# SBUF placement of the iota constants and the bias-column scratch in a four-block attention and expert-FFN kernel with hand-written semaphores

A Trainium2 kernel in raw Bass, reviewed for correctness before it was run.

## The reference

~~~python
import numpy as np
import jax
import jax.numpy as jnp
def _softmax(x, axis=-1):
    return jax.nn.softmax(x, axis=axis)
def _gelu(x):
    return jax.nn.gelu(x, approximate=True)
def _silu(x):
    return jax.nn.silu(x)
def _sigmoid(x):
    return jax.nn.sigmoid(x)
def _layernorm(x, axis=-1, eps=1e-05):
    m = jnp.mean(x, axis=axis, keepdims=True)
    v = jnp.var(x, axis=axis, keepdims=True)
    return (x - m) / jnp.sqrt(v + eps)
def _scatter_add(tgt, idx, src, axis=0):
    return tgt.at[idx].add(src)
def _segment_sum(src, seg, n):
    return jax.ops.segment_sum(src, seg, n)
kernel_name = 'mk_hybrid_d1_jaxref_r8_787530'
def setup_inputs(seed: int=0):
    np.random.seed(seed)
    _w = jnp.asarray
    def _L0_attn_a_setup():
        import jax, jax.numpy as jnp
        import numpy as np
        HEADS = 16
        DIM_HEAD = 64
        key = jax.random.key(seed)
        k1, k2, k3, k4 = jax.random.split(key, 4)
        B, T, D = (4, 128, 128)
        x = jax.random.normal(k1, (B, T, D), dtype=jnp.float32)
        w_qkv = jax.random.normal(k2, (3 * HEADS * DIM_HEAD, D), dtype=jnp.float32) * (1.0 / np.sqrt(D))
        w_out = jax.random.normal(k3, (D, HEADS * DIM_HEAD), dtype=jnp.float32) * (1.0 / np.sqrt(HEADS * DIM_HEAD))
        rel_bias = jax.random.normal(k4, (2 * 128 - 1, HEADS), dtype=jnp.float32) * 0.02
        return {'x': x, 'w_qkv': w_qkv, 'w_out': w_out, 'rel_bias': rel_bias}
    _L0_attn_a_in = _L0_attn_a_setup()
    def _L0_attn_b_setup():
        import jax, jax.numpy as jnp
        import numpy as np
        B, T, C = (64, 32, 128)
        N_HEAD, HEAD_SIZE, KV_RANK = (16, 64, 128)
        BLOCK_SIZE = 32
        key = jax.random.key(seed)
        ks = jax.random.split(key, 5)
        HD = N_HEAD * HEAD_SIZE
        def init(k, shape):
            fan_in = shape[0]
            bound = 1.0 / np.sqrt(fan_in)
            return jax.random.uniform(k, shape, jnp.float32, -bound, bound)
        return {'x': jax.random.normal(ks[0], (B, T, C), jnp.float32), 'w_kv_down': init(ks[1], (C, KV_RANK)), 'w_kv_up': init(ks[2], (KV_RANK, 2 * HD)), 'w_q': init(ks[3], (C, HD)), 'w_out': init(ks[4], (HD, C))}
    _L0_attn_b_in = _L0_attn_b_setup()
    def _L0_ffn_setup():
        import jax, jax.numpy as jnp
        import numpy as np
        B, S, D, F, E = (4, 256, 128, 512, 8)
        LN_EPS = 1e-05
        key = jax.random.key(seed)
        ks = jax.random.split(key, 6)
        sc = 0.02
        return {'x': jax.random.normal(ks[0], (B, S, D), dtype=jnp.float32), 'Wr': jax.random.normal(ks[1], (D, E), dtype=jnp.float32) * sc, 'br': jnp.zeros((E,), jnp.float32), 'ln_g': jnp.ones((D,), jnp.float32), 'ln_b': jnp.zeros((D,), jnp.float32), 'W1': jax.random.normal(ks[2], (E, D, F), dtype=jnp.float32) * sc, 'b1': jnp.zeros((E, F), jnp.float32), 'W2': jax.random.normal(ks[3], (E, F, D), dtype=jnp.float32) * sc, 'b2': jnp.zeros((E, D), jnp.float32)}
    _L0_ffn_in = _L0_ffn_setup()
    _d = {'L0_attn_a_x': _L0_attn_a_in['x'], 'L0_attn_a_w_qkv': _L0_attn_a_in['w_qkv'], 'L0_attn_a_w_out': _L0_attn_a_in['w_out'], 'L0_attn_a_rel_bias': _L0_attn_a_in['rel_bias'], 'L0_attn_b_w_kv_down': _L0_attn_b_in['w_kv_down'], 'L0_attn_b_w_kv_up': _L0_attn_b_in['w_kv_up'], 'L0_attn_b_w_q': _L0_attn_b_in['w_q'], 'L0_attn_b_w_out': _L0_attn_b_in['w_out'], 'L0_ffn_Wr': _L0_ffn_in['Wr'], 'L0_ffn_br': _L0_ffn_in['br'], 'L0_ffn_ln_g': _L0_ffn_in['ln_g'], 'L0_ffn_ln_b': _L0_ffn_in['ln_b'], 'L0_ffn_W1': _L0_ffn_in['W1'], 'L0_ffn_b1': _L0_ffn_in['b1'], 'L0_ffn_W2': _L0_ffn_in['W2'], 'L0_ffn_b2': _L0_ffn_in['b2']}
    _x0 = _d['L0_attn_a_x']
    _d['L0_attn_a_x'] = jax.random.normal(jax.random.fold_in(jax.random.key(seed), 1), (8, 256, 128), dtype=_x0.dtype)
    del _x0
    return _d
def reference(L0_attn_a_x, L0_attn_a_w_qkv, L0_attn_a_w_out, L0_attn_a_rel_bias, L0_attn_b_w_kv_down, L0_attn_b_w_kv_up, L0_attn_b_w_q, L0_attn_b_w_out, L0_ffn_Wr, L0_ffn_br, L0_ffn_ln_g, L0_ffn_ln_b, L0_ffn_W1, L0_ffn_b1, L0_ffn_W2, L0_ffn_b2):
    def _L0_attn_a_ref(x, w_qkv, w_out, rel_bias):
        import jax, jax.numpy as jnp
        import numpy as np
        HEADS = 16
        DIM_HEAD = 64
        b, t, _ = x.shape
        h, dh = (HEADS, DIM_HEAD)
        scale = dh ** (-0.5)
        qkv = x @ w_qkv.T
        qkv = qkv.reshape(b, t, dh, 3, h).transpose(3, 0, 4, 1, 2)
        q, k, v = (qkv[0], qkv[1], qkv[2])
        scores = jnp.einsum('bhid,bhjd->bhij', q, k) * scale
        rel = jnp.arange(t)[None, :] - jnp.arange(t)[:, None] + (t - 1)
        bias = rel_bias[rel]
        scores = scores + bias.transpose(2, 0, 1)[None]
        attn = jax.nn.softmax(scores, axis=-1)
        out = jnp.einsum('bhij,bhjd->bhid', attn, v)
        out = out.transpose(0, 2, 1, 3).reshape(b, t, h * dh)
        return out @ w_out.T
    def _L0_attn_b_ref(x, w_kv_down, w_kv_up, w_q, w_out):
        import jax, jax.numpy as jnp
        import numpy as np
        B, T, C = (64, 32, 128)
        N_HEAD, HEAD_SIZE, KV_RANK = (16, 64, 128)
        BLOCK_SIZE = 32
        Bx, Tx, Cx = x.shape
        HD = N_HEAD * HEAD_SIZE
        latent_kv = x @ w_kv_down
        kv = latent_kv @ w_kv_up
        k, v = (kv[..., :HD], kv[..., HD:])
        k = k.reshape(Bx, Tx, N_HEAD, HEAD_SIZE)
        v = v.reshape(Bx, Tx, N_HEAD, HEAD_SIZE)
        q = (x @ w_q).reshape(Bx, Tx, N_HEAD, HEAD_SIZE)
        scale = HEAD_SIZE ** (-0.5)
        att = jnp.einsum('bqhd,bkhd->bhqk', q, k) * scale
        causal = jnp.tril(jnp.ones((Tx, Tx), dtype=bool))
        att = jnp.where(causal, att, -jnp.inf)
        att = jax.nn.softmax(att, axis=-1)
        y = jnp.einsum('bhqk,bkhd->bqhd', att, v)
        y = y.reshape(Bx, Tx, HD)
        return y @ w_out
    def _L0_ffn_ref(x, Wr, br, ln_g, ln_b, W1, b1, W2, b2):
        import jax, jax.numpy as jnp
        import numpy as np
        B, S, D, F, E = (4, 256, 128, 512, 8)
        LN_EPS = 1e-05
        tokens_shape = x.shape[:-1]
        xt = x.reshape(-1, x.shape[-1])
        router_logits = xt @ Wr + br
        router_probs = jax.nn.softmax(router_logits, axis=-1)
        gates = jnp.max(router_probs, axis=-1, keepdims=True)
        idx = jnp.argmax(router_probs, axis=-1)
        onehot = jax.nn.one_hot(idx, E, dtype=xt.dtype)
        mu = jnp.mean(xt, axis=-1, keepdims=True)
        var = jnp.mean(jnp.square(xt - mu), axis=-1, keepdims=True)
        xn = (xt - mu) * jax.lax.rsqrt(var + LN_EPS) * ln_g + ln_b
        h = jnp.einsum('te,td,edf->tf', onehot, xn, W1) + b1[idx]
        h = jax.nn.relu(h)
        y = jnp.einsum('te,tf,efd->td', onehot, h, W2) + b2[idx]
        y = y * gates
        return y.reshape(tokens_shape + (y.shape[-1],))
    x = L0_attn_a_x
    x = x + _L0_attn_a_ref(_layernorm(x, axis=-1), L0_attn_a_w_qkv, L0_attn_a_w_out, L0_attn_a_rel_bias)
    x = x + _L0_ffn_ref(_layernorm(x, axis=-1), L0_ffn_Wr, L0_ffn_br, L0_ffn_ln_g, L0_ffn_ln_b, L0_ffn_W1, L0_ffn_b1, L0_ffn_W2, L0_ffn_b2)
    x = x + _L0_attn_b_ref(_layernorm(x, axis=-1), L0_attn_b_w_kv_down, L0_attn_b_w_kv_up, L0_attn_b_w_q, L0_attn_b_w_out)
    x = x + _L0_ffn_ref(_layernorm(x, axis=-1), L0_ffn_Wr, L0_ffn_br, L0_ffn_ln_g, L0_ffn_ln_b, L0_ffn_W1, L0_ffn_b1, L0_ffn_W2, L0_ffn_b2)
    return x
_drawn_inputs = setup_inputs
def setup_inputs(seed=0):
    import zlib
    import numpy as np
    out = dict(_drawn_inputs(seed))
    spreads = {'L0_ffn_br': (0.0, 0.1),
     'L0_ffn_ln_g': (1.0, 0.6),
     'L0_ffn_ln_b': (0.0, 2.0),
     'L0_ffn_b1': (0.0, 0.725),
     'L0_ffn_b2': (0.0, 0.1)}
    factors = {'L0_attn_a_rel_bias': 29.236, 'L0_attn_b_w_q': 8.0}
    for name, (base, spread) in spreads.items():
        noise = np.random.default_rng([zlib.crc32(name.encode()), seed]).standard_normal(out[name].shape)
        drawn = base * np.exp(spread * noise) if base else spread * noise
        out[name] = jnp.asarray(drawn.astype(out[name].dtype))
    for name, factor in factors.items():
        out[name] = (out[name] * factor).astype(out[name].dtype)
    return out
~~~

## The kernel before

This version failed with a data race:

~~~text
RaceCondition: Single-core race (core 0)
WRITE(iota_e) without proper synchronization with prior op WRITE(wqn) that updates d2 to 16, but this WRITE only waited on d2 >= 0. The prior op is SDMA packets on HWDGE queue of Activation (qActDynamicHW) engines 0,1,2,3,4,5,6,7,8,9,10,11,12,13,14,15 (#0 on engine 0).
Prior Instruction I-51 : ACT DMACopy out=[dt.float32@wqn_set+65536:[[1024, 64], [128, 8], [1, 128]]] in=[dt.float32@in_w_qkv_set+128:[[6144, 64], [256, 8], [1, 128]]] queue=qActDynamicHW mode=Copy oob_is_err=True cce_op=AluOpType.bypass single_packet=False ant_dge_precooked=False  update:S[d2]+=16
Current Instruction I-92 :  PL Memset wait:S[c_pool]>=14 out=[dt.float32@iota_e_set:[[8, 128], [1, 1]]] mode=Const constant=1090519040  update:S[c_pool]++1
~~~

~~~python
from contextlib import ExitStack
import numpy as np
import concourse.bass as bass
from concourse import mybir
F32 = mybir.dt.float32
F32R = mybir.dt.float32r
I32 = mybir.dt.int32
ALU = mybir.AluOpType
ACT = mybir.ActivationFunctionType
AX = mybir.AxisListType.X
NT = 16
NB = 8
NC = 8
NE = 8
NS = 23
EPS = 1e-5
BIG = 3.0e38
MASKED = 1.0e30
class Counter:
    def __init__(self, handle, step=1):
        self.handle, self.step, self.n = handle, step, 0
    def up(self, ins):
        ins.then_inc(self.handle, self.step)
        self.n += self.step
        return self, self.n
class Waits:
    def __init__(self):
        self.seen = {}
    def __call__(self, eng, *marks):
        for m in marks:
            if m is None:
                continue
            c, v = m
            key = (eng.engine, c)
            if self.seen.get(key, 0) < v:
                eng.wait_ge(c.handle, v)
                self.seen[key] = v
def build(nc, t):
    pe, dve, act, pool, sp = nc.tensor, nc.vector, nc.scalar, nc.gpsimd, nc.sync
    ctx = ExitStack()
    names = [0]
    def sem(name, step=1):
        return Counter(ctx.enter_context(nc.semaphore(name)), step)
    wait = Waits()
    c_pe, c_dve, c_act, c_pool = sem("c_pe"), sem("c_dve"), sem("c_act"), sem("c_pool")
    def sb(name, shape, dt=F32, scope=None):
        return (scope or ctx).enter_context(nc.sbuf_tensor(name, shape, dt))
    def dma_sem():
        names[0] += 1
        return sem(f"d{names[0]}", 16)
    def load(dst, src, eng=None, after=(), c=None):
        eng = eng or sp
        wait(eng, *after)
        c = c or dma_sem()
        return c.up(eng.dma_start(dst, src))
    ps = [ctx.enter_context(nc.psum_tensor(f"ps{i}", [128, 512], F32)) for i in range(8)]
    PT_, PX = ps[0], ps[7]
    PS = ps[1:4]
    PP = ps[4:6]
    PO = ps[6]
    xs_dram = nc.dram_tensor("xs_scratch", (NS * 128, 128), F32).ap()
    ys_dram = nc.dram_tensor("ys_scratch", (NS * 128, 128), F32).ap()
    x = sb("x", [128, NT, 128])
    w1h, w1l = sb("w1h", [128, NE * 512], F32R), sb("w1l", [128, NE * 512], F32R)
    w2h, w2l = sb("w2h", [128, NE * 512], F32R), sb("w2l", [128, NE * 512], F32R)
    b1s = sb("b1s", [128, 512], F32R)
    b2s = sb("b2s", [128, 128], F32R)
    pid = sb("pid", [128, 1])
    pidi = sb("pidi", [128, 1], I32)
    xn = sb("xn", [128, NT, 128])
    mh, ml = sb("mh", [128, 16 * 128], F32R), sb("ml", [128, 16 * 128], F32R)
    wvh, wvl = sb("wvh", [128, 1024], F32R), sb("wvl", [128, 1024], F32R)
    wo = sb("wo", [128, 8, 128])
    ident = sb("ident", [128, 128])
    tri = sb("tri", [128, 128])
    ones = sb("ones", [128, 128])
    lng, lnb = sb("lng", [128, 128]), sb("lnb", [128, 128])
    brb = sb("brb", [128, NE])
    wr = sb("wr", [128, NE])
    zero = sb("zero", [128, 128])
    half = sb("half", [128, 16])
    stats = sb("stats", [128, 2, 6])
    mv = sb("mv", [128, 2, 2])
    rstd = sb("rstd", [128, 2])
    kdh, kdl = sb("kdh", [128, 128], F32R), sb("kdl", [128, 128], F32R)
    lg = sb("lg", [128, NT, NE])
    base = ExitStack()
    a_ring = [sb(f"ring{i}", [128, 2, 2, 256], scope=base) for i in range(3)]
    a_pt = [sb(f"pt{i}", [128, 2, 512], scope=base) for i in range(2)]
    a_th = [sb(f"th{i}", [128, 512], F32R, scope=base) for i in range(2)]
    a_tl = [sb(f"tl{i}", [128, 512], F32R, scope=base) for i in range(2)]
    a_v = [sb(f"v{i}", [128, 2, 1024], scope=base) for i in range(2)]
    a_ot = sb("ot", [128, 8, 256], scope=base)
    a_xh = sb("xh", [128, 2, 128], scope=base)
    a_ph = sb("ph", [128, 2, 128], scope=base)
    a_pT = sb("pT", [128, 256], scope=base)
    a_xth = [sb(f"xth{i}", [128, 256], F32R, scope=base) for i in range(2)]
    a_xtl = [sb(f"xtl{i}", [128, 256], F32R, scope=base) for i in range(2)]
    a_lth = [sb(f"lth{i}", [128, 256], F32R, scope=base) for i in range(2)]
    a_ltl = [sb(f"ltl{i}", [128, 256], F32R, scope=base) for i in range(2)]
    a_mn = [sb(f"mn{i}", [128, 4], scope=base) for i in range(3)]
    a_sm = [sb(f"sm{i}", [128, 4], scope=base) for i in range(3)]
    a_rs = [sb(f"rs{i}", [128, 4], scope=base) for i in range(3)]
    s2 = sb("s2", [128, 2, 6], scope=base)
    m2 = sb("m2", [128, 2, 2], scope=base)
    r2 = sb("r2", [128, 2], scope=base)
    a_T = sb("T", [128, 17, 256], scope=base)
    stage = [sb(f"stage{i}", [128, 512], scope=base) for i in range(2)]
    top = dict(bytes=nc.sbuf_bytes_remaining)
    base.close()
    pre = ExitStack()
    wqn = sb("wqn", [128, 8, 128], scope=pre)
    wkn = sb("wkn", [128, 8, 128], scope=pre)
    wvn = sb("wvn", [128, 8, 128], scope=pre)
    won = sb("won", [128, 1024], scope=pre)
    pre.close()
    fs = ExitStack()
    f_xs = sb("f_xs", [128, NS, 128], scope=fs)
    f_ys = sb("f_ys", [128, NS, 128], scope=fs)
    f_xth = [sb(f"f_xth{i}", [128, 512], F32R, scope=fs) for i in range(2)]
    f_xtl = [sb(f"f_xtl{i}", [128, 512], F32R, scope=fs) for i in range(2)]
    f_h = [sb(f"f_h{i}", [128, 512], scope=fs) for i in range(2)]
    f_hth = [sb(f"f_hth{i}", [128, 512], F32R, scope=fs) for i in range(2)]
    f_htl = [sb(f"f_htl{i}", [128, 512], F32R, scope=fs) for i in range(2)]
    f_oh = [sb(f"f_oh{i}", [128, NT, NE], scope=fs) for i in range(8)]
    f_s = [sb(f"f_s{i}", [128, NT], scope=fs) for i in range(6)]
    f_e = [sb(f"f_e{i}", [128, NE], scope=fs) for i in range(6)]
    f_g = sb("f_g", [128, NS, NE], scope=fs)
    f_k16 = sb("f_k16", [128, NE, 16], scope=fs)
    f_i = sb("f_i", [128, NT], I32, scope=fs)
    f_ei = sb("f_ei", [128, NS], I32, scope=fs)
    f_ef = sb("f_ef", [128, NS], scope=fs)
    f_sel = sb("f_sel", [128, NS], F32R, scope=fs)
    bq = sb("bq", [128, 1024], scope=fs)
    bu = sb("bu", [128, 2048], scope=fs)
    bqT = sb("bqT", [128, 8, 128], scope=fs)
    bkT = sb("bkT", [128, 8, 128], scope=fs)
    bkd = sb("bkd", [128, 128], scope=fs)
    fs.close()
    iota_e = sb("iota_e", [128, NE])
    iota_k = sb("iota_k", [128, 16])
    iota_s = sb("iota_s", [128, NS])
    xv = t["x"].rearrange("b (s p) d -> p (b s) d", p=128)
    ov = t["out"].rearrange("b (s p) d -> p (b s) d", p=128)
    d_x = load(x[:, :, :], xv)
    wq3 = t["w_qkv"].rearrange("(d c h) x -> c d h x", c=3, h=16)
    c_w = dma_sem()
    for j, w in enumerate((wqn, wkn, wvn)):
        for hh in range(2):
            d_w = load(w[64 * hh:64 * hh + 64, :, :], wq3[j, :, hh::2, :], c=c_w, eng=act if hh else sp)
    d_won = load(won[:, :], t["w_out_a"])
    d_T = load(a_T[:, 0:16, :], t["bias"], eng=act)
    d_wr = load(wr[:, :], t["Wr"])
    c_b = dma_sem()
    load(lng[:, :], t["ln_g"].rearrange("(a d) -> a d", a=1).broadcast_to((128, 128)), c=c_b)
    load(lnb[:, :], t["ln_b"].rearrange("(a d) -> a d", a=1).broadcast_to((128, 128)), c=c_b)
    d_b = load(brb[:, :], t["br"].rearrange("(a d) -> a d", a=1).broadcast_to((128, NE)), c=c_b)
    def setup(ins):
        k = c_pool.up(ins)
        wait(pool, k)
        return k
    k_z = setup(pool.memset(zero[:, :], 0.0))
    setup(pool.memset(ident[:, :], 0.0))
    k_id = setup(pool.affine_select(out=ident[:, :], in_=ident[:, :], compare_op=ALU.not_equal, fill=1.0,
                                    base=0, pattern=[[-1, 128]], channel_multiplier=1))
    k_h = setup(pool.memset(half[:, :], -0.5))
    setup(pool.memset(ones[:, :], 1.0))
    k_tri = setup(pool.affine_select(out=tri[:, :], in_=ones[:, :], compare_op=ALU.is_gt, fill=0.0,
                                     base=0, pattern=[[1, 128]], channel_multiplier=-1))
    k_T0 = setup(pool.memset(a_T[:, 16, :], 0.0))
    setup(pool.memset(b1s[:, :].bitcast(F32), 0.0))
    k_b0 = setup(pool.memset(b2s[:, :].bitcast(F32), 0.0))
    setup(pool.memset(pid[:, :], -1.0))
    for row in (0, 32):
        setup(pool.iota(pidi[row:row + NE, :], pattern=[[0, 1]], base=0, channel_multiplier=1))
        k_pid = setup(pool.tensor_copy(pid[row:row + NE, :], pidi[row:row + NE, :]))
    for e in range(NE):
        setup(pool.memset(iota_e[:, e:e + 1], float(NE - e)))
    for e in range(16):
        setup(pool.memset(iota_k[:, e:e + 1], float(128 * e)))
    for e in range(NS):
        k_iota = setup(pool.memset(iota_s[:, e:e + 1], float(e)))
    c_z = dma_sem()
    wait(act, k_z)
    for s in range(NS):
        d_zero = c_z.up(act.dma_start(xs_dram[128 * s:128 * s + 128, :], zero[:, :]))
    def split(high, low, src, after, scale=None, he=act, le=dve):
        wait(he, *after)
        cnt = {id(act): c_act, id(dve): c_dve, id(pool): c_pool}
        if he is act:
            i = act.activation(high, src, ACT.Copy, scale=1.0 if scale is None else scale)
        else:
            i = he.tensor_copy(high, src)
        a = cnt[id(he)].up(i)
        wait(le, a, *after)
        if scale is None:
            i = le.tensor_tensor(low, src, high.bitcast(F32), ALU.subtract)
        else:
            i = le.scalar_tensor_tensor(low, src, scale, high.bitcast(F32), ALU.mult, ALU.subtract)
        return a, cnt[id(le)].up(i)
    def three(out, ah, al, bh, bl, first=True, last=True):
        pe.matmul(out, ah, bh, start=first, stop=False)
        pe.matmul(out, al, bh, start=False, stop=False)
        return pe.matmul(out, ah, bl, start=False, stop=last)
    def tr(out, src):
        return pe.transpose(out, src, ident[:, :])
    free = [None] * 8
    wait(pe, d_w, k_id)
    k_m = []
    for g in range(4):
        bank = ps[g]
        for j in range(4):
            h = 4 * g + j
            c, hh = h // 2, h % 2
            i = pe.matmul(bank[:, 128 * j:128 * j + 128], wqn[64 * hh:64 * hh + 64, c, :],
                          wkn[64 * hh:64 * hh + 64, c, :], start=True, stop=True)
        k = c_pe.up(i)
        r = slice(512 * g, 512 * g + 512)
        k_m += split(mh[:, r], ml[:, r], bank[:, :], [k], scale=-0.125)
    for g in range(2):
        bank = ps[4 + g]
        for j in range(4):
            i = tr(bank[:, 128 * j:128 * j + 128], wvn[:, 4 * g + j, :])
        k = c_pe.up(i)
        r = slice(512 * g, 512 * g + 512)
        k_m += split(wvh[:, r], wvl[:, r], bank[:, :], [k])
    wait(pe, d_won)
    for g in range(2):
        bank = ps[6 + g]
        for j in range(4):
            i = tr(bank[:, 128 * j:128 * j + 128], won[:, 512 * g + 128 * j:512 * g + 128 * j + 128])
        k = c_pe.up(i)
        wait(act, k)
        k_m.append(c_act.up(act.copy(wo[:, 4 * g:4 * g + 4, :], bank[:, :].rearrange("p (a b) -> p a b", a=4))))
    k_wa = [c_pe, c_pe.n]
    wait(pool, d_T, k_T0)
    tc = a_T[:, 0:16, 255:256]
    wait(dve, d_T)
    cst = f_s[0]
    cT = sb("cT", [128, 16])
    k = c_dve.up(dve.tensor_copy(cT[:, :], tc.rearrange("p a b -> p (a b)")))
    wait(dve, k)
    k_T = c_dve.up(dve.tensor_tensor(a_T[:, 0:16, :], cT[:, :].rearrange("p (a b) -> p a b", b=1).broadcast_to((128, 16, 256)),
                                     a_T[:, 0:16, :], ALU.subtract))
    k_weights = k_m + [k_T, k_T0]
    stage_free = [None, None]
    chunks = []
    for e in range(NE):
        chunks.append((w1h, w1l, e, t["W1"][e]))
        chunks.append((w2h, w2l, e, t["W2"][e].rearrange("(c p) d -> p c d", p=128)))
    c_st = [dma_sem(), dma_sem()]
    k_ff = [None]
    def stage_chunk(n):
        if n >= len(chunks):
            return
        h, l, e, src = chunks[n]
        s = stage[n % 2]
        dst = s[:, :] if len(src.shape) == 2 else s[:, :].rearrange("p (c d) -> p c d", c=4)
        d = load(dst, src, after=[stage_free[n % 2]], c=c_st[n % 2])
        r = slice(512 * e, 512 * e + 512)
        _, stage_free[n % 2] = split(h[:, r], l[:, r], s[:, :], [d], he=pool, le=pool)
        k_ff[0] = stage_free[n % 2]
    def stage_bias(src, dst, w):
        s, c = stage[0], c_st[0]
        for row in (0, 32):
            d = load(s[row:row + NE, 0:w], src, after=[stage_free[0]], c=c)
        wait(pool, d, k_b0)
        pool.tensor_copy(dst[0:NE, :], s[0:NE, 0:w])
        a = c_pool.up(pool.tensor_copy(dst[32:32 + NE, :], s[32:32 + NE, 0:w]))
        wait(pool, a)
        stage_free[0] = c_pool.up(pool.tensor_tensor(dst[32:32 + NE, :], s[32:32 + NE, 0:w],
                                                     dst[32:32 + NE, :].bitcast(F32), ALU.subtract))
        k_ff[0] = stage_free[0]
    def norm(src, dst, st, m, r, after, gain=False):
        wait(dve, *after)
        for j in range(2):
            k = c_dve.up(dve.bn_stats(st[:, j, :], src[:, j, :]))
        wait(dve, k)
        for j in range(2):
            k = c_dve.up(dve.bn_aggr(m[:, j, :], st[:, j, :]))
        wait(dve, k)
        k = c_dve.up(dve.tensor_scalar(r[:, :], m[:, :, 1], EPS, None, ALU.add))
        wait(pool, k, k_h)
        k = c_pool.up(pool.tensor_tensor(r[:, :], r[:, :], half[:, 0:2], ALU.pow))
        wait(dve, k)
        for j in range(2):
            k = c_dve.up(dve.tensor_scalar(dst[:, j, :], src[:, j, :], m[:, j, 0:1], r[:, j:j + 1],
                                           ALU.subtract, ALU.mult))
        if not gain:
            return k
        wait(pool, k, d_b)
        bc = lambda a: a[:, :].rearrange("p (a d) -> p a d", a=1).broadcast_to((128, 2, 128))
        k = c_pool.up(pool.tensor_tensor(dst, dst, bc(lng), ALU.mult))
        wait(pool, k)
        return c_pool.up(pool.tensor_tensor(dst, dst, bc(lnb), ALU.add))
    def attention(stage_b, x_ready, w_ready, table, table_ready, extra):
        causal = stage_b
        xT, lT, V = {}, {}, {}
        k_T_, k_tH, k_tL, k_S, k_mn, k_exp, k_nrm, k_TR, k_PT, k_PV, k_O = ({} for _ in range(11))
        k_out, k_xh_free, k_psx, k_post = {}, [None], [None], {}
        k_x = {}
        last_T = {}
        def pre_a(b):
            k_x[b] = norm(x[:, 2 * b:2 * b + 2, :], a_xh[:, :, :], stats, mv, rstd,
                          [x_ready(b), k_xh_free[0]])
        def pre_b(b):
            wait(pe, k_x[b], k_psx[0], k_id)
            for j in range(2):
                i = tr(PX[:, 128 * j:128 * j + 128], a_xh[:, j, :])
            k = c_pe.up(i)
            k_xh_free[0] = k
            gone = [k_S.get(8 * (b - 2) + 7), k_V.get((b - 2, 3))] if not stage_b else [k_lat.get(b - 2), k_T_.get(8 * (b - 2) + 7)]
            xT[b] = split(a_xth[b % 2][:, :], a_xtl[b % 2][:, :], PX[:, 0:256], [k, *gone])
            k_psx[0] = xT[b][1]
        k_lat = {}
        k_V = {}
        def pre_c(b):
            wait(pe, *xT[b], k_psx[0], *w_ready)
            k = k_lat[b] = c_pe.up(three(PX[:, 0:256], kdh[:, :], kdl[:, :], a_xth[b % 2][:, :], a_xtl[b % 2][:, :]))
            lT[b] = split(a_lth[b % 2][:, :], a_ltl[b % 2][:, :], PX[:, 0:256],
                          [k, k_S.get(8 * (b - 2) + 7), k_V.get((b - 2, 3))])
            k_psx[0] = lT[b][1]
        def key(b):
            return (a_lth, a_ltl, lT) if stage_b else (a_xth, a_xtl, xT)
        def values(b, n):
            H, L, marks = key(b)
            j, half_ = n // 2, n % 2
            wait(pe, *marks[b], k_psx[0], *w_ready)
            r = slice(512 * half_, 512 * half_ + 512)
            c = slice(128 * j, 128 * j + 128)
            k = k_V[(b, n)] = c_pe.up(three(PX[:, :], H[b % 2][:, c], L[b % 2][:, c], wvh[:, r], wvl[:, r]))
            wait(act, k, k_PV.get(8 * (b - 2) + 7))
            k_psx[0] = V[(b, n)] = c_act.up(act.copy(a_v[b % 2][:, j, r], PX[:, :]))
        def T(u):
            b, c = divmod(u, 8)
            wait(pe, *xT[b], *w_ready, k_tL.get(u - 1))
            for hh in range(2):
                h = 2 * c + hh
                r = slice(128 * h, 128 * h + 128)
                i = three(PT_[:, 256 * hh:256 * hh + 256], mh[:, r], ml[:, r], a_xth[b % 2][:, :], a_xtl[b % 2][:, :])
            k = k_T_[u] = c_pe.up(i)
            k_tH[u], k_tL[u] = split(a_th[u % 2][:, :], a_tl[u % 2][:, :], PT_[:, :], [k, k_S.get(u - 2)])
        def S(u):
            b, c = divmod(u, 8)
            H, L, marks = key(b)
            wait(pe, k_tH[u], k_tL[u], *marks[b])
            ring, mn, sm, rs = a_ring[u % 3], a_mn[u % 3], a_sm[u % 3], a_rs[u % 3]
            for hh in range(2):
                n = 2 * u + hh
                bank = PS[n % 3]
                wait(pe, k_mn.get(n - 3))
                for it in range(2):
                    w = 128 if causal and it == 0 else 256
                    q = slice(256 * hh + 128 * it, 256 * hh + 128 * it + 128)
                    i = three(bank[:, 256 * it:256 * it + w], a_th[u % 2][:, q], a_tl[u % 2][:, q],
                              H[b % 2][:, 0:w], L[b % 2][:, 0:w])
                k = c_pe.up(i)
                wait(dve, k, k_TR.get(2 * (u - 3) + hh), table_ready)
                for it in range(2):
                    w = 128 if causal and it == 0 else 256
                    k2 = c_dve.up(dve.tensor_tensor_reduce(
                        ring[:, hh, it, 0:w], bank[:, 256 * it:256 * it + w], table(2 * c + hh, it), 1.0, BIG,
                        ALU.add, ALU.min, mn[:, 2 * hh + it:2 * hh + it + 1]))
                k_mn[n] = k2
                wait(act, k2, k_nrm.get(u - 3))
                for it in range(2):
                    w = 128 if causal and it == 0 else 256
                    q = slice(2 * hh + it, 2 * hh + it + 1)
                    k3 = c_act.up(act.activation(ring[:, hh, it, 0:w], ring[:, hh, it, 0:w], ACT.Exp,
                                                 bias=mn[:, q], scale=-1.0, accum_out=sm[:, q]))
            k_S[u] = k
            wait(dve, k3)
            k4 = c_dve.up(dve.reciprocal(rs[:, :], sm[:, :]))
            wait(pool, k4, k3)
            for hh in range(2):
                for it in range(2):
                    w = 128 if causal and it == 0 else 256
                    q = slice(2 * hh + it, 2 * hh + it + 1)
                    k5 = c_pool.up(pool.tensor_scalar(ring[:, hh, it, 0:w], ring[:, hh, it, 0:w], rs[:, q], 1.0,
                                                      ALU.mult, ALU.mult))
            k_nrm[u] = k5
        def TR(u):
            ring = a_ring[u % 3]
            wait(pe, k_nrm[u])
            for hh in range(2):
                n = 2 * u + hh
                bank = PP[hh]
                wait(pe, k_PT.get(n - 2))
                for jt in range(2):
                    for it in range(2):
                        if causal and jt > it:
                            continue
                        i = tr(bank[:, 256 * jt + 128 * it:256 * jt + 128 * it + 128],
                               ring[:, hh, it, 128 * jt:128 * jt + 128])
                k = k_TR[n] = c_pe.up(i)
                eng, cnt = (dve, c_dve) if hh else (act, c_act)
                wait(eng, k, k_PV.get(u - 2))
                cp = dve.tensor_copy if hh else act.copy
                if causal:
                    cp(a_pt[u % 2][:, hh, 0:256], bank[:, 0:256])
                    k_PT[n] = cnt.up(cp(a_pt[u % 2][:, hh, 384:512], bank[:, 384:512]))
                else:
                    k_PT[n] = cnt.up(cp(a_pt[u % 2][:, hh, :], bank[:, :]))
        def PV(u):
            b, c = divmod(u, 8)
            wait(pe, k_PT[2 * u], k_PT[2 * u + 1], V[(b, 3)], k_O.get(u - 1))
            for jt in range(2):
                lo = 128 if causal and jt == 1 else 0
                for hh in range(2):
                    i = pe.matmul(PO[64 * hh:64 * hh + 64, lo:256],
                                  a_v[b % 2][:, jt, 128 * c + 64 * hh:128 * c + 64 * hh + 64],
                                  a_pt[u % 2][:, hh, 256 * jt + lo:256 * jt + 256], start=(jt == 0), stop=(jt == 1))
            k = k_PV[u] = c_pe.up(i)
            wait(dve, k, k_out.get(b - 1))
            k_O[u] = c_dve.up(dve.tensor_copy(a_ot[:, c, :], PO[:, 0:256]))
        def out(b):
            wait(pe, k_O[8 * b + 7], k_psx[0], *w_ready)
            for j in range(2):
                for c in range(8):
                    i = pe.matmul(PX[:, 128 * j:128 * j + 128], a_ot[:, c, 128 * j:128 * j + 128], wo[:, c, :],
                                  start=(c == 0), stop=(c == 7))
            k = k_out[b] = c_pe.up(i)
            xx = x[:, 2 * b:2 * b + 2, :]
            wait(dve, k, k_x[b])
            k = k_psx[0] = c_dve.up(dve.tensor_tensor(xx, PX[:, 0:256].rearrange("p (a d) -> p a d", a=2), xx, ALU.add))
            k1 = norm(xx, a_ph[:, :, :], s2, m2, r2, [k, k_phfree[0]])
            k_post[b] = k1
            k2 = norm(a_ph[:, :, :], xn[:, 2 * b:2 * b + 2, :], s2, m2, r2, [k1], gain=True)
            k_xn.append(k2)
        k_phfree = [None]
        k_xn = []
        k_lg = []
        def post_b(b):
            wait(pe, k_post[b], k_psx[0])
            for j in range(2):
                i = tr(PX[:, 128 * j:128 * j + 128], a_ph[:, j, :])
            k = c_pe.up(i)
            wait(act, k, k_pT_free[0])
            k_psx[0] = k_pT[0] = c_act.up(act.copy(a_pT[:, :], PX[:, 0:256]))
            k_phfree[0] = k_xn[-1]
            k_phpe[0] = k
        k_pT_free, k_pT, k_phpe = [None], [None], [None]
        def post_c(b):
            wait(pe, k_pT[0], d_wr)
            for j in range(2):
                i = pe.matmul(PX[:, 8 * j:8 * j + 8], a_pT[:, 128 * j:128 * j + 128], wr[:, :], start=True, stop=True)
            k = k_pT_free[0] = c_pe.up(i)
            wait(dve, k, d_b)
            k_psx[0] = c_dve.up(dve.tensor_tensor(
                lg[:, 2 * b:2 * b + 2, :], PX[:, 0:16].rearrange("p (a e) -> p a e", a=2),
                brb[:, :].rearrange("p (a e) -> p a e", a=1).broadcast_to((128, 2, NE)), ALU.add))
            k_lg.append(k_psx[0])
        n_u = 8 * NB
        pre_a(0)
        pre_b(0)
        if stage_b:
            pre_c(0)
        for s in range(n_u + 12):
            b, c = divmod(s, 8)
            if s < n_u:
                T(s)
            if s < n_u and c < 4:
                values(b, c)
            if 1 <= s <= n_u:
                S(s - 1)
            if b + 1 < NB and c == 3:
                pre_a(b + 1)
            if b + 1 < NB and c == 5:
                pre_b(b + 1)
            if b + 1 < NB and c == 6 and stage_b:
                pre_c(b + 1)
            if 3 <= s < n_u + 3:
                TR(s - 3)
            if s >= 12 and (s - 12) % 8 == 0:
                out((s - 12) // 8)
            if 4 <= s < n_u + 4:
                PV(s - 4)
            if s >= 14 and (s - 14) % 8 == 0:
                post_b((s - 14) // 8)
            if s >= 15 and (s - 15) % 8 == 0:
                post_c((s - 15) // 8)
            extra(s)
        post_b(NB - 1) if n_u + 12 <= 8 * NB - 8 + 14 else None
        post_c(NB - 1) if n_u + 12 <= 8 * NB - 8 + 15 else None
        return k_xn, k_lg
    def experts(k_xn, k_lg, first, finish, fill):
        E3 = lambda a: a.rearrange("p (t e) -> p t e", e=1).broadcast_to((128, NT, NE))
        T3 = lambda a: a.rearrange("p (t e) -> p t e", t=1).broadcast_to((128, NT, NE))
        A, B, C, D, OH, IN, TOT, CUM = f_oh
        mx, sm, gate, mk, pos = f_s[0:5]
        def V(i):
            k = c_dve.up(i)
            wait(dve, k)
            return k
        wait(dve, *k_lg)
        L3 = lg[:, :, :]
        k0 = V(dve.tensor_reduce(mx[:, :], L3, AX, ALU.max))
        k1 = V(dve.tensor_tensor(A[:, :, :], L3, E3(mx[:, :]), ALU.subtract))
        wait(act, k1)
        k2 = c_act.up(act.activation(B[:, :, :], A[:, :, :], ACT.Exp))
        V(dve.tensor_tensor(C[:, :, :], L3, E3(mx[:, :]), ALU.is_ge))
        V(dve.tensor_tensor(D[:, :, :], C[:, :, :], T3(iota_e[:, :]), ALU.mult))
        V(dve.tensor_reduce(mk[:, :], D[:, :, :], AX, ALU.max))
        k_oh = V(dve.tensor_tensor(OH[:, :, :], D[:, :, :], E3(mk[:, :]), ALU.is_equal))
        wait(pe, k_oh, k_tri)
        ohf = OH[:, :, :].rearrange("p t e -> p (t e)")
        pe.matmul(ps[0][:, 0:128], tri[:, :], ohf, start=True, stop=True)
        k_c = c_pe.up(pe.matmul(ps[1][:, 0:128], ones[:, :], ohf, start=True, stop=True))
        wait(dve, k2)
        V(dve.tensor_reduce(sm[:, :], B[:, :, :], AX, ALU.add))
        k_gate = V(dve.reciprocal(gate[:, :], sm[:, :]))
        wait(dve, k_c)
        f3 = lambda a: a.rearrange("p (t e) -> p t e", e=NE)
        V(dve.tensor_copy(TOT[:, :, :], f3(ps[1][:, 0:128])))
        src, dst = TOT, CUM
        for d in (1, 2, 4, 8):
            dve.tensor_copy(dst[:, 0:d, :], src[:, 0:d, :])
            V(dve.tensor_tensor(dst[:, d:, :], src[:, d:, :], src[:, 0:NT - d, :], ALU.add))
            src, dst = dst, (A if d % 4 == 1 else (B if d == 2 else C))
        inc = src
        tot = f_e[0]
        V(dve.tensor_copy(tot[:, :], inc[:, NT - 1, :]))
        V(dve.tensor_tensor(f_k16[:, :, :], tot[:, :].rearrange("p (e k) -> p e k", k=1).broadcast_to((128, NE, 16)),
                            iota_k[:, :].rearrange("p (e k) -> p e k", e=1).broadcast_to((128, NE, 16)), ALU.is_gt))
        V(dve.tensor_reduce(f_e[1][:, :], f_k16[:, :, :], AX, ALU.add))
        a, o = f_e[1], [f_e[2], f_e[3], f_e[4]]
        for n, d in enumerate((1, 2, 4)):
            dve.tensor_copy(o[n][:, 0:d], a[:, 0:d])
            V(dve.tensor_tensor(o[n][:, d:], a[:, d:], a[:, 0:NE - d], ALU.add))
            a = o[n]
        V(dve.tensor_tensor(f_e[5][:, :], a[:, :], f_e[1][:, :], ALU.subtract))
        V(dve.tensor_scalar(f_e[5][:, :], f_e[5][:, :], 128.0, None, ALU.mult))
        V(dve.tensor_tensor(IN[:, :, :], inc[:, :, :], TOT[:, :, :], ALU.subtract))
        V(dve.tensor_tensor(IN[:, :, :], f3(ps[0][:, 0:128]), IN[:, :, :], ALU.add))
        V(dve.tensor_tensor(IN[:, :, :], IN[:, :, :], T3(f_e[5][:, :]), ALU.add))
        V(dve.tensor_tensor(IN[:, :, :], IN[:, :, :], OH[:, :, :], ALU.mult))
        V(dve.tensor_reduce(pos[:, :], IN[:, :, :], AX, ALU.add))
        k_pos = V(dve.tensor_copy(f_i[:, :], pos[:, :]))
        V(dve.tensor_tensor(f_g[:, :, :], iota_s[:, :].rearrange("p (s e) -> p s e", e=1).broadcast_to((128, NS, NE)),
                            a[:, :].rearrange("p (s e) -> p s e", s=1).broadcast_to((128, NS, NE)), ALU.is_ge))
        V(dve.tensor_reduce(f_ef[:, :], f_g[:, :, :], AX, ALU.add))
        V(dve.tensor_scalar(f_ef[:, :], f_ef[:, :], float(NE - 1), None, ALU.min))
        k_ei = V(dve.tensor_copy(f_ei[:, :], f_ef[:, :]))
        wait(dve, k_pid)
        k_sel = V(dve.tensor_scalar(f_sel[:, :], f_ef[:, :], pid[:, 0:1], None, ALU.is_equal))
        c_sc = dma_sem()
        wait(pool, k_pos, *k_xn, d_zero)
        for j in range(NT):
            d_sc = c_sc.up(pool.indirect_dma_start(
                xs_dram, bass.IndirectOffsetOnAxis(ap=f_i[:, j:j + 1].bitcast(mybir.dt.uint32), axis=0), xn[:, j, :], None))
        wait(sp, d_sc)
        groups = [(4 * g, min(4 * g + 4, NS)) for g in range(6)]
        xsv = xs_dram.rearrange("(s p) d -> p s d", p=128)
        ysv = ys_dram.rearrange("(s p) d -> p s d", p=128)
        d_xs = [load(f_xs[:, a0:a1, :], xsv[:, a0:a1, :]) for a0, a1 in groups]
        fill()
        k_x, k_h, k_th, k_y = {}, {}, {}, {}
        k_hm, k_xfree, k_ht, k_ym = {}, {}, {}, {}
        wait(pe, k_ei)
        def XT(g):
            a0, a1 = groups[g]
            bank = ps[g % 2]
            wait(pe, d_xs[g], k_x.get(g - 2, (None, k_gate))[1])
            for s in range(a0, a1):
                i = tr(bank[:, 128 * (s - a0):128 * (s - a0) + 128], f_xs[:, s, :])
            k = c_pe.up(i)
            n = 128 * (a1 - a0)
            k_x[g] = split(f_xth[g % 2][:, 0:n], f_xtl[g % 2][:, 0:n], bank[:, 0:n],
                           [k, k_hm.get(4 * (g - 2) + 3)])
        def H(s):
            g, j = divmod(s, 4)
            bank = ps[2 + s % 2]
            wait(pe, *k_x[g], k_h.get(s - 2), k_ff[0], k_sel)
            r = slice(128 * j, 128 * j + 128)
            e = pe.value_load(f_ei[0:1, s:s + 1], min_val=0, max_val=NE - 1)
            wh, wl = w1h[:, bass.ds(e * 512, 512)], w1l[:, bass.ds(e * 512, 512)]
            three(bank[:, :], f_xth[g % 2][:, r], f_xtl[g % 2][:, r], wh, wl, last=False)
            i = pe.matmul(bank[:, :], f_sel[:, s:s + 1].broadcast_to((128, 128)), b1s[:, :], start=False, stop=True)
            k = k_hm[s] = c_pe.up(i)
            wait(act, k, k_th.get(s - 2))
            k_h[s] = c_act.up(act.activation(f_h[s % 2][:, :], bank[:, :], ACT.Relu))
        def HT(s):
            bank = ps[4 + s % 2]
            wait(pe, k_h[s], k_ht.get(s - 2, (None, None))[1])
            for f in range(4):
                i = tr(bank[:, 128 * f:128 * f + 128], f_h[s % 2][:, 128 * f:128 * f + 128])
            k = k_th[s] = c_pe.up(i)
            k_ht[s] = split(f_hth[s % 2][:, :], f_htl[s % 2][:, :], bank[:, :], [k, k_ym.get(s - 2)])
        def Y(s):
            bank = ps[6 + s % 2]
            wait(pe, *k_ht[s], k_y.get(s - 2))
            e = pe.value_load(f_ei[0:1, s:s + 1], min_val=0, max_val=NE - 1)
            o = bank[:, 0:128]
            for f in range(4):
                r = slice(128 * f, 128 * f + 128)
                hh_, hl_ = f_hth[s % 2][:, r], f_htl[s % 2][:, r]
                three(o, hh_, hl_, w2h[:, bass.ds(e * 512 + 128 * f, 128)], w2l[:, bass.ds(e * 512 + 128 * f, 128)],
                      first=(f == 0), last=False)
            i = pe.matmul(o, f_sel[:, s:s + 1].broadcast_to((128, 128)), b2s[:, :], start=False, stop=True)
            k = k_ym[s] = c_pe.up(i)
            wait(dve, k)
            k_y[s] = c_dve.up(dve.tensor_copy(f_ys[:, s, :], o))
        d_ys = []
        XT(0)
        XT(1)
        for s in range(NS + 2):
            if s < NS:
                H(s)
            if s % 4 == 3 and s // 4 + 2 < 6:
                XT(s // 4 + 2)
            if 1 <= s <= NS:
                HT(s - 1)
            if s >= 2:
                Y(s - 2)
                for a0, a1 in groups:
                    if s - 2 == a1 - 1:
                        d_ys.append(load(ysv[:, a0:a1, :], f_ys[:, a0:a1, :], after=[k_y[s - 2]]))
        wait(pool, *d_ys)
        c_ga = dma_sem()
        got = f_xs
        marks = []
        for j in range(NT):
            d = c_ga.up(pool.indirect_dma_start(
                got[:, j, :], None, ys_dram, bass.IndirectOffsetOnAxis(ap=f_i[:, j:j + 1].bitcast(mybir.dt.uint32), axis=0)))
        wait(dve, d, k_gate)
        for j in range(NT):
            k = c_dve.up(dve.scalar_tensor_tensor(x[:, j, :], got[:, j, :], gate[:, j:j + 1], x[:, j, :],
                                                  ALU.mult, ALU.add))
            marks.append(k)
            finish(j, k)
        return marks
    def all_done():
        return [(c, c.n) for c in (c_pe, c_dve, c_act, c_pool) if c.n]
    def barrier():
        m = all_done()
        for eng in (pe, dve, act, pool, sp):
            wait(eng, *m)
    barrier()
    def extra_a(s):
        if s % 2 == 0 and s // 2 < 16:
            stage_chunk(s // 2)
        if s == 34:
            stage_bias(t["b1"], b1s, 512)
        if s == 40:
            stage_bias(t["b2"], b2s, 128)
    TA = a_T[:, :, :].rearrange("p a b -> p (a b)")
    def table_a(h, it):
        if it == 1:
            return TA[:, 256 * h:256 * h + 256]
        o = TA[:, 256 * h + 128:256 * h + 256]
        return bass.AP(o.tensor, o.offset, [list(o.ap[0]), [4096 - 256 * h - 128, 2], [1, 128]])
    k_xn, k_lg = attention(False, lambda b: d_x, k_weights, table_a, k_T, extra_a)
    barrier()
    d_bq = load(bq[:, :], t["w_q"])
    d_bu = load(bu[:, :], t["w_kv_up"])
    d_bd = load(bkd[:, :], t["w_kv_down"])
    d_bo = load(wo[:, :, :], t["w_out_b"].rearrange("(c p) n -> p c n", p=128))
    k_wb = [d_bo]
    def weights_b():
        n = 0
        for src, dst, d in ((bq, bqT, d_bq), (bu, bkT, d_bu)):
            for g in range(2):
                bank = ps[2 + n]
                n += 1
                wait(pe, d)
                for j in range(4):
                    i = tr(bank[:, 128 * j:128 * j + 128], src[:, 512 * g + 128 * j:512 * g + 128 * j + 128])
                k = c_pe.up(i)
                wait(act, k)
                k = c_act.up(act.copy(dst[:, 4 * g:4 * g + 4, :], bank[:, :].rearrange("p (a b) -> p a b", a=4)))
        wait(pe, k)
        for g in range(4):
            bank = ps[2 + g]
            for j in range(4):
                h = 4 * g + j
                c, hh = h // 2, h % 2
                i = pe.matmul(bank[:, 128 * j:128 * j + 128], bqT[64 * hh:64 * hh + 64, c, :],
                              bkT[64 * hh:64 * hh + 64, c, :], start=True, stop=True)
            k = c_pe.up(i)
            r = slice(512 * g, 512 * g + 512)
            k_wb.extend(split(mh[:, r], ml[:, r], bank[:, :], [k], scale=-0.125))
        k_wb.extend(split(wvh[:, :], wvl[:, :], bu[:, 1024:2048], [d_bu]))
        k_wb.extend(split(kdh[:, :], kdl[:, :], bkd[:, :], [d_bd]))
        wait(pe, *k_wb)
    experts(k_xn, k_lg, True, lambda j, k: None, weights_b)
    barrier()
    CM = a_T[:, 0, :]
    k = c_pool.up(pool.memset(CM, 0.0))
    wait(pool, k)
    k_cm = c_pool.up(pool.affine_select(out=CM, in_=CM, compare_op=ALU.is_ge, fill=MASKED, base=128,
                                        pattern=[[-1, 256]], channel_multiplier=1))
    k_xn, k_lg = attention(True, lambda b: None, k_wb,
                           lambda h, it: CM if it == 1 else CM[:, 128:256], k_cm, lambda s: None)
    barrier()
    c_o = dma_sem()
    last = []
    def finish(j, k):
        if j % 4 == 3:
            last.append(load(ov[:, j - 3:j + 1, :], x[:, j - 3:j + 1, :], after=[k], c=c_o))
    experts(k_xn, k_lg, False, finish, lambda: None)
    wait(sp, last[-1])
    print("left", top, nc.sbuf_bytes_remaining)
    ctx.close()
_INS = ["L0_attn_a_x", "L0_attn_a_w_qkv", "L0_attn_a_w_out", "L0_attn_b_w_kv_down", "L0_attn_b_w_kv_up",
        "L0_attn_b_w_q", "L0_attn_b_w_out", "L0_ffn_Wr", "L0_ffn_br", "L0_ffn_ln_g", "L0_ffn_ln_b",
        "L0_ffn_W1", "L0_ffn_b1", "L0_ffn_W2", "L0_ffn_b2"]
_SHORT = {"L0_attn_a_x": "x", "L0_attn_a_w_qkv": "w_qkv", "L0_attn_a_w_out": "w_out_a",
          "L0_attn_b_w_kv_down": "w_kv_down", "L0_attn_b_w_kv_up": "w_kv_up", "L0_attn_b_w_q": "w_q",
          "L0_attn_b_w_out": "w_out_b", "L0_ffn_Wr": "Wr", "L0_ffn_br": "br", "L0_ffn_ln_g": "ln_g",
          "L0_ffn_ln_b": "ln_b", "L0_ffn_W1": "W1", "L0_ffn_b1": "b1", "L0_ffn_W2": "W2", "L0_ffn_b2": "b2"}
def kernel(**inputs):
    import concourse.bacc as bacc
    from concourse.bass_utils import run_bass_kernel_spmd
    nc = bacc.Bacc("TRN2", target_bir_lowering=False, num_devices=1)
    arrays, t = {}, {}
    def give(name, a):
        arrays[f"in_{name}"] = a
        t[name] = nc.dram_tensor(f"in_{name}", a.shape, mybir.dt.from_np(a.dtype), kind="ExternalInput").ap()
    for name in _INS:
        a = np.ascontiguousarray(inputs[name])
        give(_SHORT[name], a)
    rel = np.ascontiguousarray(inputs["L0_attn_a_rel_bias"])
    index = np.minimum(127 + np.arange(256)[None, :] - np.arange(128)[:, None], 254)
    give("bias", np.ascontiguousarray(rel[index].transpose(0, 2, 1)))
    t["out"] = nc.dram_tensor("out_0", (8, 256, 128), F32, kind="ExternalOutput").ap()
    build(nc, t)
    r = run_bass_kernel_spmd(nc, [arrays], core_ids=[0])
    return r.results[0]["out_0"]
~~~

## The change

The kernel runs attention, a routed expert FFN, causal latent attention and a second expert FFN on one core, with every semaphore placed by hand. Three SBUF lifetimes (`pre`, `base`, `fs`) share one address range through ExitStacks that are closed early. The change allocates `iota_e`, `iota_k`, `iota_s` and `cT` with the permanent tiles, ahead of those scopes. They then have addresses of their own and can be written while the weight loads are in flight. The unused alias `cst` is dropped.

~~~diff
--- before.py
+++ after.py
@@ -83,8 +83,12 @@
     mv = sb("mv", [128, 2, 2])
     rstd = sb("rstd", [128, 2])
     kdh, kdl = sb("kdh", [128, 128], F32R), sb("kdl", [128, 128], F32R)
     lg = sb("lg", [128, NT, NE])
+    iota_e = sb("iota_e", [128, NE])
+    iota_k = sb("iota_k", [128, 16])
+    iota_s = sb("iota_s", [128, NS])
+    cT = sb("cT", [128, 16])
     base = ExitStack()
     a_ring = [sb(f"ring{i}", [128, 2, 2, 256], scope=base) for i in range(3)]
     a_pt = [sb(f"pt{i}", [128, 2, 512], scope=base) for i in range(2)]
     a_th = [sb(f"th{i}", [128, 512], F32R, scope=base) for i in range(2)]
@@ -136,11 +140,8 @@
     bqT = sb("bqT", [128, 8, 128], scope=fs)
     bkT = sb("bkT", [128, 8, 128], scope=fs)
     bkd = sb("bkd", [128, 128], scope=fs)
     fs.close()
-    iota_e = sb("iota_e", [128, NE])
-    iota_k = sb("iota_k", [128, 16])
-    iota_s = sb("iota_s", [128, NS])
     xv = t["x"].rearrange("b (s p) d -> p (b s) d", p=128)
     ov = t["out"].rearrange("b (s p) d -> p (b s) d", p=128)
     d_x = load(x[:, :, :], xv)
     wq3 = t["w_qkv"].rearrange("(d c h) x -> c d h x", c=3, h=16)
@@ -235,10 +236,8 @@
     k_wa = [c_pe, c_pe.n]
     wait(pool, d_T, k_T0)
     tc = a_T[:, 0:16, 255:256]
     wait(dve, d_T)
-    cst = f_s[0]
-    cT = sb("cT", [128, 16])
     k = c_dve.up(dve.tensor_copy(cT[:, :], tc.rearrange("p a b -> p (a b)")))
     wait(dve, k)
     k_T = c_dve.up(dve.tensor_tensor(a_T[:, 0:16, :], cT[:, :].rearrange("p (a b) -> p a b", b=1).broadcast_to((128, 16, 256)),
                                      a_T[:, 0:16, :], ALU.subtract))
~~~

## The check

The check is the build for the chip, then a run in the instruction-level simulator with its race detector on. The run must end, and the outputs must be finite and agree with the reference within bounds. The ways it can end:

A. it passes
B. a data race: two accesses to the same memory (SBUF, PSUM or DRAM) that nothing orders, a PSUM bank conflict among them
C. a semaphore race: a wait that different increments can meet, or an increment or clear that is not ordered with a wait and can change what the wait sees
D. deadlock or hang: instructions wait on each other for ever, whether the build finds the cycle, the simulator stops, or the run times out
E. NaN or inf turns up in an output or on the way
F. wrong values: finite, but they differ from the reference by more than the check allows
G. a read of memory that was never written or still holds another tile's data, or an access out of bounds
H. the build refuses the kernel: no space, an operand or instruction that the hardware rules do not allow, or a check of the builder such as low-precision accumulation
I. the chip stops the program with an error

## The review, before the run

**SBUF placement.** The permanent tiles, with the four moved ones (32+64+92+64 B), come to about 118,220 B per partition. `base` adds about 86,232 B, so the peak is about 204,450 B against roughly 212,990 B usable. The earlier layout was only 252 B smaller at that peak and it built. No `sb(...)` call remains after `fs.close()`, so nothing permanent can land on scoped bytes.

**Overlap of scopes.**
- `pre` covers offsets 0–16,384 of the shared range, which is the rings and `pt0`. `a_T` starts at about 64,900 and `stage` at about 82,300, so the early `d_T` load and the `k_T0` memset miss the weight loads.
- The rings are first written after `barrier()`. PE has by then passed `wait(pe, d_w, k_id)` and `wait(pe, d_won)`.
- `fs` ends at about 71,284 and overlaps `a_T`. It is touched only after the barrier that closes attention.
- `CM` lands on `bqT` and is written after the next barrier.
- `cT` has one writer and one reader, both DVE, with `wait(dve, k)` between.

**DMA semaphores.**
- `c_w` takes six increments and is waited on only at 96; `c_b` only at 48; `c_z` only at 368; `c_sc` and `c_ga` only at 256.
- `c_st` is reloaded only after `stage_free`.
- Every wait names an instruction emitted earlier, so no cycle can form.

**Attention buffers.**
- `a_th` waits on `k_S.get(u - 2)`, and the ring on `k_TR.get(2 * (u - 3) + hh)`. `a_pt` waits on `k_PV.get(u - 2)`, `a_ot` on `k_out.get(b - 1)`, and `a_v` on `k_PV.get(8 * (b - 2) + 7)`. Each mark exists when asked for.
- `a_ph` is read by PE in `post_b`, and `k_phpe` is never waited on. The next writer waits for `k_out[b]`, a later PE count, which covers it.

**PSUM.**
- Every user of bank 7 passes through `k_psx`. Bank 0 is held by `k_tL`, banks 1–3 by `k_mn.get(n - 3)`, banks 4–5 by `k_PT`, bank 6 by `k_O`.
- In `experts`, XT(0) names `k_gate`, which precedes the DVE reads of `ps[0]` and `ps[1]`. `wait(pe, k_ei)` comes after both reads and closes this.
- PV opens two groups in one bank, on partitions 0–63 and 64–127. The Trainium skill's PSUM page says a first matmul clears written-bits per bank and quadrant, so the halves are independent.

**Indices and maths.**
- At most 15+8 = 23 tiles are needed, so `NS = 23` suffices.
- The prefix chain ends with `inc` in `C`, after its mask has been used.
- `table_a` yields rel[254] minus bias, and the right half of row tile 0 points at the zero plane 16. Softmax ignores the constant.
- In the causal stage, the skipped block, columns 256–384 of `a_pt`, is never read.
- All rows of `xs_dram` are zeroed before the scatter, and stale padding in the second pass is finite.

**DRAM reuse.** SP waits for `d_sc` before loading `f_xs`, and Pool waits for all of `d_ys` before gathering. The second scatter follows the first loads through PE and the barrier.

**Least trust.** The sixteen scatters into `xs_dram` are in flight together with no order between them. Their rows are disjoint because `pos` is a permutation into slots. A race check that took the whole tensor as each one's footprint would still object. Next comes `table_a(h, 0)`, whose [128, 2, 128] operand meets [128, 256] operands in `tensor_tensor_reduce`. The builder accepted it, but the earlier run stopped too soon to execute it. Routing near-ties are a small numeric risk, held down by the three-product split.

No unordered pair remains in the code as traced.

A 0.57, B 0.14, C 0.03, D 0.02, E 0.03, F 0.10, G 0.04, H 0.05, I 0.02

Forecast: A.

## The result

The version failed with a data race.

~~~text
PsumBankConflict: PSUM bank conflict (core 0): PE WRITE(ps0) and the earlier PE WRITE(ps0) both use PSUM bank 0, partitions 0-31, and nothing orders them: the earlier instruction is PE instruction #1 and engine PE is only synchronized with PE instructions through #0. PSUM collision: two Tensor Engine matmuls from different row tiles (stationary operands at SBUF partitions 0 and 64, tiling mode 64x128) write the same PSUM bank quadrant (partitions 0-127 and 0-127) without ordering. The PE array runs different row tiles of one tiling mode concurrently; on trn2 this is NRT error 1004 (PSUM_COLLISION) at 4 or more fp32 columns per matmul and silently wrong sums at 1-2 columns. Order the two with a semaphore wait, or put them on different banks. (neuron-cc's scheduler fences such pairs, in a pass concourse does not run; Tile serializes the accesses to each PSUM bank.)
Prior Instruction I-212 :  PE Matmult wait:S[c_pool]>=3 out=[dt.float32@ps0_set:[[512, 128], [1, 128]]] in=[dt.float32@wkn_set:[[1024, 64], [1, 128]], dt.float32@wqn_set:[[1024, 64], [1, 128]]] start_tensor_calc=True stop_tensor_calc=True tile_size=(64, 128) tile_position=(0, 0) 
Current Instruction I-213 :  PE Matmult out=[dt.float32@ps0_set+128:[[512, 128], [1, 128]]] in=[dt.float32@wkn_set+65536:[[1024, 64], [1, 128]], dt.float32@wqn_set+65536:[[1024, 64], [1, 128]]] start_tensor_calc=True stop_tensor_calc=True tile_size=(64, 128) tile_position=(64, 0) 
~~~

## The repair

A later version passed the same check. Against the failing version:

~~~diff
--- before.py
+++ after.py
@@ -205,19 +205,23 @@
         return pe.matmul(out, ah, bl, start=False, stop=last)
     def tr(out, src):
         return pe.transpose(out, src, ident[:, :])
+    def products(q, k, banks):
+        marks = []
+        for g in range(2):
+            for hh in range(2):
+                bank = banks[2 * g + hh]
+                rows = slice(64 * hh, 64 * hh + 64)
+                for j in range(4):
+                    i = pe.matmul(bank[:, 128 * j:128 * j + 128], q[rows, 4 * g + j, :], k[rows, 4 * g + j, :],
+                                  start=True, stop=True)
+                m = c_pe.up(i)
+                v = [w[:, :].rearrange("p (c h n) -> p h c n", h=2, n=128)[:, hh, 4 * g:4 * g + 4, :] for w in (mh, ml)]
+                marks += split(*v, bank[:, :].rearrange("p (c n) -> p c n", c=4), [m], scale=-0.125)
+        return marks
     free = [None] * 8
     wait(pe, d_w, k_id)
     k_m = []
-    for g in range(4):
-        bank = ps[g]
-        for j in range(4):
-            h = 4 * g + j
-            c, hh = h // 2, h % 2
-            i = pe.matmul(bank[:, 128 * j:128 * j + 128], wqn[64 * hh:64 * hh + 64, c, :],
-                          wkn[64 * hh:64 * hh + 64, c, :], start=True, stop=True)
-        k = c_pe.up(i)
-        r = slice(512 * g, 512 * g + 512)
-        k_m += split(mh[:, r], ml[:, r], bank[:, :], [k], scale=-0.125)
+    k_m += products(wqn, wkn, ps[0:4])
     for g in range(2):
         bank = ps[4 + g]
         for j in range(4):
@@ -263,11 +267,10 @@
         s, c = stage[0], c_st[0]
         for row in (0, 32):
             d = load(s[row:row + NE, 0:w], src, after=[stage_free[0]], c=c)
-        wait(pool, d, k_b0)
-        pool.tensor_copy(dst[0:NE, :], s[0:NE, 0:w])
-        a = c_pool.up(pool.tensor_copy(dst[32:32 + NE, :], s[32:32 + NE, 0:w]))
-        wait(pool, a)
-        stage_free[0] = c_pool.up(pool.tensor_tensor(dst[32:32 + NE, :], s[32:32 + NE, 0:w],
+        wait(pool, d, (c_pool, c_pool.n))
+        setup(pool.tensor_copy(dst[0:NE, :], s[0:NE, 0:w]))
+        setup(pool.tensor_copy(dst[32:32 + NE, :], s[32:32 + NE, 0:w]))
+        stage_free[0] = setup(pool.tensor_tensor(dst[32:32 + NE, :], s[32:32 + NE, 0:w],
                                                      dst[32:32 + NE, :].bitcast(F32), ALU.subtract))
         k_ff[0] = stage_free[0]
     def norm(src, dst, st, m, r, after, gain=False):
@@ -668,16 +671,7 @@
                 wait(act, k)
                 k = c_act.up(act.copy(dst[:, 4 * g:4 * g + 4, :], bank[:, :].rearrange("p (a b) -> p a b", a=4)))
         wait(pe, k)
-        for g in range(4):
-            bank = ps[2 + g]
-            for j in range(4):
-                h = 4 * g + j
-                c, hh = h // 2, h % 2
-                i = pe.matmul(bank[:, 128 * j:128 * j + 128], bqT[64 * hh:64 * hh + 64, c, :],
-                              bkT[64 * hh:64 * hh + 64, c, :], start=True, stop=True)
-            k = c_pe.up(i)
-            r = slice(512 * g, 512 * g + 512)
-            k_wb.extend(split(mh[:, r], ml[:, r], bank[:, :], [k], scale=-0.125))
+        k_wb.extend(products(bqT, bkT, ps[2:6]))
         k_wb.extend(split(wvh[:, :], wvl[:, :], bu[:, 1024:2048], [d_bu]))
         k_wb.extend(split(kdh[:, :], kdl[:, :], bkd[:, :], [d_bd]))
         wait(pe, *k_wb)
~~~

## Which parts matter

Each of these was run through the same check:

- only the part of the repair at lines 208 to 208 (from `free = [None] * 8`) of the failing version: failed with a data race, as before
- only the part of the repair at lines 266 to 270 (from `wait(pool, d, k_b0)`) of the failing version: failed with a data race, as before
- the repair without its part at lines 211 to 220 (from `for g in range(4):`) of the failing version: failed with a data race, as before
- the repair without its part at lines 266 to 270 (from `wait(pool, d, k_b0)`) of the failing version: failed with a data race ("RaceCondition: Serialization hazard (Pool instruction with Q7 core 2 reading SBUF partitions 32-47 then Pool instruction with Q7 core 0 reading SBUF partitions 32-47): the earlier instruction is Pool instruction #251 and engine Pool is only synchronized with Pool instructions through #239 when the current instruction issues; two Q7 cores both reading, or both writing, the same 16 SBUF partitions at the same time can corrupt data and hang the Pool engine (seen on trn2 hardware). Make the Pool engine wait for the earlier instruction's completion before it ")
- the repair without its part at lines 671 to 680 (from `for g in range(4):`) of the failing version: failed with a data race, as before

## Why

**The fault.** It is in the setup loop that builds the per-head products, which the change did not touch:

`i = pe.matmul(bank[:, 128 * j:128 * j + 128], wqn[64 * hh:64 * hh + 64, c, :],` with `wkn[64 * hh:64 * hh + 64, c, :], start=True, stop=True)`, where `bank = ps[g]` and `c, hh = h // 2, h % 2`.

Each operand covers 64 partitions, so each matmul uses half of the array's rows. The half is chosen by `hh`, which flips on every `j`, while the bank changes only with `g`. Each bank therefore gets four matmuls from row tiles 0, 64, 0, 64. Each of them writes all 128 partitions, and no wait stands between them. `k = c_pe.up(i)` marks only the fourth and serves the later evacuation.

**The message, counted out.**
- I-212 writes `ps0_set` at column 0 with `tile_position=(0, 0)`. That is g=0, j=0, h=0. Its wait `c_pool>=3` is `k_id`, the third `setup` call.
- I-213 writes `ps0_set+128`, which is j=1, so h=1, c=0, hh=1.
- Its operands start at +65536. A row of `wqn` holds 8 × 128 = 1024 elements, so this is partition 64, `tile_position=(64, 0)`.

The columns are disjoint, but the bank and the quadrants are the same. Program order on PE does not separate two row tiles of one mode.

**Relation to the change.** The same loop stands in the earlier version, whose run stopped at the `iota_e` write (I-92). The move of `iota_*` and `cT` is kept in the version that passes, so it removed that earlier race and has no part in this one.

**The repair.** `products` gives each pair (g, hh) its own bank, `banks[2 * g + hh]`. All four matmuls into a bank then come from one row tile, and matmuls of different row tiles go to different banks. The rearranged view of `mh` and `ml` sends the result for c, hh to column 128·(2c+hh) = 128·h, so the layout the readers expect is unchanged. This cures the collision and does not merely silence the check.

The runs of parts show the following.
- The definition of `products` alone, with no caller, changes nothing.
- Without the replacement of the first loop, the check fails as before.
- Without the replacement in `weights_b`, it also fails as before. That loop has the same shape, with `bank = ps[2 + g]` and rows of `bqT` and `bkT` chosen by `hh`.

Both loops must therefore change.

**A second, separate fault.** The `stage_bias` part alone does not help. The repair without it fails with a Pool serialization hazard: Q7 cores 2 and 0 both read partitions 32-47, and Pool is synchronized only through #239 when #251 is the earlier instruction. In `stage_bias`, `wait(pool, d, k_b0)` does not cover the Pool work issued just before, and the first copy carries no mark. The repair waits for `(c_pool, c_pool.n)` and after each step. That orders the instructions, so it is a cure too.

**Not settled.** The message does not name the two Pool instructions in the code. A likely pair is a 128-partition operation and a copy that starts at partition 32. No run separates the waits within that part. It is also not shown whether putting a semaphore wait between the matmuls of a bank, which the message suggests, would be enough for the two loops (not run).

## On a chip

Yes. The Trainium skill's PSUM page reports that, on trn2, TensorE writes from different row tiles of one tiling mode into one bank and quadrant raise the collision error, status 1004, at 4 or more fp32 columns per matmul; these matmuls write 128. The second fault, in `stage_bias`, is harmful on a chip only by the tool message's word.

## The review in hindsight

The PSUM section begins "Every user of bank 7 passes through `k_psx`. Bank 0 is held by `k_tL`, banks 1–3 by `k_mn.get(n - 3)`". It lists the banks' users inside `attention` and part of `experts` only. The two loops that write `ps[g]` and `ps[2 + g]` from 64-row operands were never traced as PSUM writers, so "No unordered pair remains in the code as traced" rested on an incomplete list.

Nowhere does it ask whether PE writes from different row tiles need ordering between them. The review used the PSUM page for the written-bits of PV's two halves, but not its rule on row tiles. The slice `wqn[64 * hh:64 * hh + 64, c, :]`, with `c, hh = h // 2, h % 2` inside one `bank`, shows alternating row tiles before any run.

The review noted that "the earlier run stopped too soon to execute it", but only for `table_a`. The same doubt applies to all the code that the earlier run had not reached, these loops included.

For `stage_bias` it checked only the reuse of the stage buffer, and not Pool against Pool.

The 14% given to B pointed at the scatters. The repair leaves those and `table_a` unchanged, and that version passes, so both doubts are closed. The SBUF placement account agrees with the runs.

## What to carry to other kernels

When matmuls contract over fewer than 128 partitions, write down the start partition of the operands and the PSUM bank for each one. Two row tiles of one mode must not write the same bank and quadrant without a wait or an explicit drain between them, even on disjoint columns; the repair here gave each row tile its own banks. A run that stops at its first race does not clear the code it had not reached, so after fixing one race audit all of that code, and look for a second copy of any faulty loop.
